# A change to a kernel

A Trainium2 kernel in raw Bass. Each change is traced through the code before it is run; then its result is given, and at the end why.

## The inputs

From the reference program:

~~~python
kernel_name = 'mk_adj_preln_d1_adj_r2_463647'
_drawn_inputs = setup_inputs
def setup_inputs(seed: int=0):
    np.random.seed(seed)
    _w = jnp.asarray
    def _rec_inputs():
        import jax
        import jax.numpy as jnp
        _gk = jax.random.key(seed)
        x = 7.22e-05 + 1 * jax.random.normal(jax.random.fold_in(_gk, 1), (64, 128, 256), jnp.float32)
        _w = (1.0 + jnp.arange(128, dtype=jnp.float32)) ** (-0.5)
        _w = _w / _w.mean()
        _pij = jnp.clip(0.03125 * _w[:, None] * _w[None, :], 0.0, 1.0)
        _a = jax.random.uniform(jax.random.fold_in(_gk, 2), (128, 128)) < _pij
        adj = _a.astype(jnp.int32)
        return (x, adj)
    x, adj = _rec_inputs()
    def _L0_gnn_setup():
        import jax, jax.numpy as jnp
        import numpy as np
        LEAKY_ALPHA = 0.01
        NEG_INF = -1000000000.0
        LN_EPS = 1e-05
        def _gat_heads(x, adj, W, a):
            O = W.shape[-1]
            Wh = jnp.einsum('bnf,hfo->bhno', x, W)
            f1 = jnp.einsum('bhno,ho->bhn', Wh, a[:, :O])
            f2 = jnp.einsum('bhno,ho->bhn', Wh, a[:, O:])
            e = f1[:, :, :, None] + f2[:, :, None, :]
            e = jnp.where(e > 0, e, LEAKY_ALPHA * e)
            e = jnp.where(adj[None, None] > 0, e, NEG_INF)
            attn = jax.nn.softmax(e, axis=-1)
            return jnp.einsum('bhnm,bhmo->bhno', attn, Wh)
        key = jax.random.key(seed)
        ks = jax.random.split(key, 10)
        B, N, F_in, F_hid, H, F_out, D_ff = (8, 1024, 256, 256, 4, 256, 256)
        s = 0.05
        return {'enc_inputs': jax.random.normal(ks[0], (B, N, F_in), jnp.float32), 'adj': jax.random.randint(ks[1], (N, N), 0, 2, jnp.int32), 'W_heads': jax.random.normal(ks[2], (H, F_in, F_hid), jnp.float32) * s, 'a_heads': jax.random.normal(ks[3], (H, 2 * F_hid), jnp.float32) * s, 'W_out': jax.random.normal(ks[4], (H * F_hid, F_out), jnp.float32) * s, 'a_out': jax.random.normal(ks[5], (2 * F_out,), jnp.float32) * s, 'w1': jax.random.normal(ks[6], (F_out, D_ff), jnp.float32) * s, 'b1': jnp.zeros((D_ff,), jnp.float32), 'w2': jax.random.normal(ks[7], (D_ff, F_out), jnp.float32) * s, 'b2': jnp.zeros((F_out,), jnp.float32), 'ln_gamma': jnp.ones((F_out,), jnp.float32), 'ln_beta': jnp.zeros((F_out,), jnp.float32)}
    _L0_gnn_all = _L0_gnn_setup()
    _L0_gnn_in = {k: v for k, v in _L0_gnn_all.items() if k in ('W_heads', 'a_heads', 'W_out', 'a_out', 'w1', 'b1', 'w2', 'b2', 'ln_gamma', 'ln_beta')}
    del _L0_gnn_all
    return {'x': x, 'adj': adj, 'L0_gnn_W_heads': _L0_gnn_in['W_heads'], 'L0_gnn_a_heads': _L0_gnn_in['a_heads'], 'L0_gnn_W_out': _L0_gnn_in['W_out'], 'L0_gnn_a_out': _L0_gnn_in['a_out'], 'L0_gnn_w1': _L0_gnn_in['w1'], 'L0_gnn_b1': _L0_gnn_in['b1'], 'L0_gnn_w2': _L0_gnn_in['w2'], 'L0_gnn_b2': _L0_gnn_in['b2'], 'L0_gnn_ln_gamma': _L0_gnn_in['ln_gamma'], 'L0_gnn_ln_beta': _L0_gnn_in['ln_beta']}
def setup_inputs(seed=0):
    import zlib
    import numpy as np
    out = dict(_drawn_inputs(seed))
    spreads = {'L0_gnn_b1': (0.0, 0.1),
     'L0_gnn_b2': (0.0, 0.1),
     'L0_gnn_ln_gamma': (1.0, 0.2),
     'L0_gnn_ln_beta': (0.0, 0.1)}
    factors = {}
    for name, (base, spread) in spreads.items():
        noise = np.random.default_rng([zlib.crc32(name.encode()), seed]).standard_normal(out[name].shape)
        drawn = base * np.exp(spread * noise) if base else spread * noise
        out[name] = jnp.asarray(drawn.astype(out[name].dtype))
    for name, factor in factors.items():
        out[name] = (out[name] * factor).astype(out[name].dtype)
    return out
~~~

## The kernel

This version passes the check below. Parts that the changes do not touch are left out, as marked.

~~~python
from contextlib import ExitStack
import concourse.bass as bass
from concourse import mybir
F32 = mybir.dt.float32
F32R = mybir.dt.float32r
I32 = mybir.dt.int32
ALU = mybir.AluOpType
ACT = mybir.ActivationFunctionType
AX_X = mybir.AxisListType.X
BIG = float(2.0 ** 100)
ALPHA = 0.01
EPS = 1e-5
def gat_block(nc, x, adj, W_heads, a_heads, W_out, a_out, w1, b1, w2, b2, gamma, beta, out):
    B, N, F = x.shape
    H, _, O = W_heads.shape
    P = 128
    assert N == P and F == O == 2 * P and H == 4
    PAIRS = B // 2
    KC = F // P
    HC = H * O // P
    WC = H * O + 2 * H
    G = 3
    GW = WC // G
    F1, F2 = H * O, H * O + H
    WO = O + 2
# ... lines 26 to 28 left out
    with ExitStack() as ctx:
        def sb(name, shape, dt=F32):
            return ctx.enter_context(nc.sbuf_tensor(name, [P] + shape, dt))
        def ps(name, banks):
            return ctx.enter_context(nc.psum_tensor(name, [P, banks, 512], F32))
        def sem(name):
            return ctx.enter_context(nc.semaphore(name))
# ... lines 36 to 52 left out
        ttr_out = sb("ttr_out", [O])
        b1_col = sb("b1_col", [KC])
        b2_b = sb("b2_b", [O])
        gamma_b = sb("gamma_b", [O])
# ... lines 57 to 102 left out
        oT_lo = sb("oT_lo", [KC, 2 * N], F32R)
        ff = sb("ff", [KC, 2 * N])
        ff_hi = sb("ff_hi", [KC, 2 * N], F32R)
        ff_lo = sb("ff_lo", [KC, 2 * N], F32R)
        y2 = sb("y2", [2, O])
        stats2 = sb("stats2", [2, 6])
# ... lines 109 to 122 left out
        ffn_ps = ps("ffn_ps", 1)
        at_v = at_ps[:, :, :].rearrange("p k c -> p (k c)")
        sc_v = sc_ps[:, :, :].rearrange("p k (h b m) -> p (k h) b m", h=2, b=2)
        sc_bank0, sc_bank1 = sc_ps[:, 0, :], sc_ps[:, 1, :]
        mix, ffn = mix_ps[:, 0, :], ffn_ps[:, 0, :]
        hT_bank = wh_ps[:, 0, :]
        def halves(bank):
            return bank.rearrange("p (a c) -> p a c", a=2)
# ... lines 131 to 149 left out
        w12_lo_set = sem("w12_lo_set")
# ... lines 151 to 207 left out
        oT_hi_set = sem("oT_hi_set")
        oT_lo_set = sem("oT_lo_set")
        ff1_done = sem("ff1_done")
        ff_set = sem("ff_set")
        ff_hi_set = sem("ff_hi_set")
        ff_lo_set = sem("ff_lo_set")
        ff2_done = sem("ff2_done")
        y2_set = sem("y2_set")
# ... lines 216 to 226 left out
        def exists(p):
            return 0 <= p < PAIRS if isinstance(p, int) else True
        def later(p, first):
            return p >= first if isinstance(p, int) else True
        def count(per_pair, p, k):
            return p * per_pair + k
        def loaded(p, par):
            return (p - par) * 8 + 16
        FIRST, LAST = 4, PAIRS - 3
        UNROLL = 2
        LOOPED = (LAST + 1 - FIRST) // UNROLL * UNROLL
        def periods(eng, period):
            for i in range(FIRST):
                period(i, i % 2)
            with eng.Fori(0, LOOPED // UNROLL) as it:
                for i in range(FIRST, FIRST + UNROLL):
                    period(it * UNROLL + i, i % 2)
            for i in range(FIRST + LOOPED, PAIRS + 3):
                period(i, i % 2)
        block = ctx.enter_context(nc.Block())
        @block.sync
        def _(sp):
# ... lines 249 to 257 left out
            sp.dma_start(w12_raw[:, 1, :, :], w2.rearrange("(c p) o -> p c o", p=P)).then_inc(w12_in, 16)
            sp.dma_start(b1_col[:, :], b1.rearrange("(c p) -> p c", p=P), allow_slow_non_contiguous=True).then_inc(rows_in, 16)
            for row, src in ((b2_b, b2), (gamma_b, gamma), (beta_b, beta)):
                sp.dma_start(row[:, :], src.rearrange("(u c) -> u c", u=1).to_broadcast([P, O])).then_inc(rows_in, 16)
            def period(i, par):
                if exists(i + 1):
                    p = i + 1
                    if later(p, 2):
                        sp.wait_ge(hn_set, count(1, p - 2, 1))
                    sp.dma_start(x_sb[:, 1 - par, :, :], x_pairs[p]).then_inc(x_in[1 - par], 16)
                if exists(i - 2):
                    p = i - 2
                    if later(p, 2):
                        sp.wait_ge(xrb_set, count(1, p - 2, 1))
                    sp.dma_start(xr[:, par, :, :], x_pairs[p]).then_inc(xr_in[par], 16)
                if exists(i - 3):
                    p = i - 3
                    sp.wait_ge(out_set, count(1, p, 1))
                    sp.dma_start(out_pairs[p], out_sb[:, :, :]).then_inc(stored, 16)
# ... lines 277 to 279 left out
        def _(pe):
            def product(dst, w_hi, w_lo, m_hi, m_lo, hi_ready=None, lo_ready=None):
                n = len(w_hi)
                for c in range(n):
                    pe.matmul(dst, w_hi[c], m_hi[c], start=(c == 0), stop=False)
                    pe.matmul(dst, w_hi[c], m_lo[c], start=False, stop=False)
                if lo_ready is not None:
                    lo_ready()
                for c in range(n):
                    last = pe.matmul(dst, w_lo[c], m_hi[c], start=False, stop=(c == n - 1))
                return last
            def transpose_h(p):
                pe.wait_ge(hn_set, count(1, p, 1))
                if later(p, 1):
                    pe.wait_ge(wh_set, count(6, p - 1, 5))
                for k in range(KC):
                    for b in range(2):
                        last = pe.transpose(hT_bank[:, (k * 2 + b) * N:(k * 2 + b + 1) * N],
                                            hn[:, b, k * P:(k + 1) * P], ident[:, :])
                last.then_inc(hT_done, 1)
# ... lines 300 to 314 left out
            def rows_of_f2(p):
                pe.wait_ge(f2_cols_set, count(1, p, 1))
                if later(p, 1):
                    pe.wait_ge(probT_set, count(2, p - 1, 1))
                for b in range(2):
                    last = pe.matmul(sc_bank0[:, b * N:(b + 1) * N], f2_cols[:, b, :], ident_r[:, :],
                                     start=True, stop=True)
                last.then_inc(f2_rows_done, 1)
            def spread_f2(p):
                pe.wait_ge(f2_rows_set, count(1, p, 1))
                if later(p, 1):
                    pe.wait_ge(probT_set, count(2, p - 1, 2))
                if isinstance(p, int) and p == 0:
                    pe.wait_ge(head_rows_set, 2)
                for h in range(H):
                    last = pe.matmul(sc_ps[:, h // 2, (h % 2) * 2 * N:(h % 2 + 1) * 2 * N], head_rows[:, h, :],
                                     f2_rows[:, :], start=True, stop=True)
                last.then_inc(f2_bcast_done, 1)
            def transpose_prob(p, b):
                pe.wait_ge(prob_set, count(2, p, b + 1))
                if b == 0 and later(p, 1):
                    pe.wait_ge(g_rows_set, count(1, p - 1, 1))
                pe.wait_ge(masked_set, count(2, p, 2))
                for h in range(H):
                    last = pe.transpose(sc_ps[:, b, h * N:(h + 1) * N], prob[:, b, h, :], ident[:, :])
                last.then_inc(probT_done, 1)
            def attend(p, b, par):
                pe.wait_ge(probT_set, count(2, p, b + 1))
                pe.wait_ge(wh_set, count(6, p, 6))
                if b == 1 or later(p, 1):
                    pe.wait_ge(y1_set, count(2, p, b))
                for c in range(HC):
                    last = pe.matmul(at_v[:, c * N:(c + 1) * N], wh[:, par, b, c * P:(c + 1) * P],
                                     probT[:, b, c // 2, :], start=True, stop=True)
                last.then_inc(at_done, 1)
            def project_out(p, b):
                pe.wait_ge(hc_hi_set, count(2, p, b + 1))
                if isinstance(p, int) and p == 0 and b == 0:
                    pe.wait_ge(wo_hi_set, 1)
                    pe.wait_ge(wo_lo_set, 1)
                if b == 0 and later(p, 1):
                    pe.wait_ge(probT2_set, count(1, p - 1, 1))
                if b == 1:
                    pe.wait_ge(wh2_set, count(2, p, 1))
                product(mix[:, 0:WO],
                        [hc_hi[:, b, c, :] for c in range(HC)], [hc_lo[:, b, c, :] for c in range(HC)],
                        [wo_hi[:, c, :] for c in range(HC)], [wo_lo[:, c, :] for c in range(HC)],
                        lo_ready=lambda: pe.wait_ge(hc_lo_set, count(2, p, b + 1))).then_inc(wo_done, 1)
            def rows_of_g(p):
                pe.wait_ge(g_cols_set, count(1, p, 1))
                if not isinstance(p, int) or p + 1 < PAIRS:
                    pe.wait_ge(masked_set, count(2, p + 1, 2))
                for b in range(2):
                    last = pe.matmul(sc_bank0[:, b * N:(b + 1) * N], g_cols[:, b, :], ident_r[:, :],
                                     start=True, stop=True)
                last.then_inc(g_rows_done, 1)
            def spread_g(p):
                pe.wait_ge(g_rows_set, count(1, p, 1))
                pe.wait_ge(wh2_set, count(2, p, 2))
                pe.matmul(mix[:, 0:2 * N], one_head_rows[:, :], g_rows[:, :],
                          start=True, stop=True).then_inc(g_bcast_done, 1)
            def transpose_prob2(p):
                pe.wait_ge(exp2_set, count(1, p, 1))
                pe.wait_ge(masked2_set, count(1, p, 1))
                for b in range(2):
                    last = pe.transpose(mix[:, b * N:(b + 1) * N], prob2[:, b, :], ident[:, :])
                last.then_inc(probT2_done, 1)
            def attend2(p):
                pe.wait_ge(probT2_set, count(1, p, 1))
                if later(p, 1):
                    pe.wait_ge(y2_set, count(1, p - 1, 1))
                for b in range(2):
                    last = pe.matmul(ffn[:, b * O:(b + 1) * O], probT2[:, b, :], wh2[:, b, 0:O],
                                     start=True, stop=True)
                last.then_inc(at2_done, 1)
            def transpose_o(p):
                pe.wait_ge(o2_set, count(1, p, 1))
                for k in range(KC):
                    for b in range(2):
                        last = pe.transpose(ffn[:, (k * 2 + b) * N:(k * 2 + b + 1) * N],
                                            o2[:, b, k * P:(k + 1) * P], ident[:, :])
                last.then_inc(oT_done, 1)
            def feed_forward1(p):
                pe.wait_ge(oT_hi_set, count(1, p, 1))
                pe.wait_ge(oT_lo_set, count(1, p, 1))
                if isinstance(p, int) and p == 0:
                    pe.wait_ge(w12_hi_set, 1)
                    pe.wait_ge(w12_lo_set, 1)
                for c in range(KC):
                    cols = slice(c * P, (c + 1) * P)
                    last = product(ffn[:, c * 2 * N:(c + 1) * 2 * N],
                                   [w12_hi[:, 0, k, cols] for k in range(KC)], [w12_lo[:, 0, k, cols] for k in range(KC)],
                                   [oT_hi[:, k, :] for k in range(KC)], [oT_lo[:, k, :] for k in range(KC)])
                last.then_inc(ff1_done, 1)
            def feed_forward2(p):
                pe.wait_ge(ff_hi_set, count(1, p, 1))
                pe.wait_ge(ff_lo_set, count(1, p, 1))
                for b in range(2):
                    t = slice(b * N, (b + 1) * N)
                    last = product(ffn[:, b * O:(b + 1) * O],
                                   [ff_hi[:, c, t] for c in range(KC)], [ff_lo[:, c, t] for c in range(KC)],
                                   [w12_hi[:, 1, c, :] for c in range(KC)], [w12_lo[:, 1, c, :] for c in range(KC)])
                last.then_inc(ff2_done, 1)
            pe.wait_ge(ident_set, 1)
            transpose_h(0)
            pe.wait_ge(ident_r_set, 1)
            def period(i, par):
                N_, A, B_, C = exists(i + 1), exists(i), exists(i - 1), exists(i - 2)
                if A:
                    project(i, 0, 0)
                if C:
                    spread_g(i - 2)
                if A:
                    project(i, 0, 1)
                if B_:
                    transpose_prob(i - 1, 0)
                if A:
                    project(i, 0, 2)
                if B_:
                    transpose_prob(i - 1, 1)
                    attend(i - 1, 0, 1 - par)
                if C:
                    transpose_prob2(i - 2)
                if A:
                    project(i, 1, 0)
                    project(i, 1, 1)
                if C:
                    attend2(i - 2)
                if A:
                    project(i, 1, 2)
                if N_:
                    transpose_h(i + 1)
                if B_:
                    attend(i - 1, 1, 1 - par)
                if A:
                    rows_of_f2(i)
                if C:
                    transpose_o(i - 2)
                if B_:
                    project_out(i - 1, 0)
                if A:
                    spread_f2(i)
                if C:
                    feed_forward1(i - 2)
                if B_:
                    project_out(i - 1, 1)
                if C:
                    feed_forward2(i - 2)
                if B_:
                    rows_of_g(i - 1)
            periods(pe, period)
        @block.scalar
        def _(act):
            def h_hi(p):
                act.wait_ge(hT_done, count(1, p, 1))
                if later(p, 1):
                    act.wait_ge(wh_done, count(6, p - 1, 6))
                act.activation(hT_hi[:, :, :].rearrange("p k t -> p (k t)"), hT_bank, ACT.Relu).then_inc(hT_hi_set, 1)
            def normalize1(p, par):
                act.wait_ge(nbias1_set, count(1, p, 1))
                if later(p, 1):
                    act.wait_ge(hT_done, count(1, p - 1, 1))
                for b in range(2):
                    last = act.activation(hn[:, b, :], x_sb[:, par, b, :], ACT.Identity,
                                          bias=nbias1[:, b:b + 1], scale=rstd1[:, b:b + 1])
                last.then_inc(hn_set, 1)
            def normalize2(p):
                act.wait_ge(nbias2_set, count(1, p, 1))
                if later(p, 1):
                    act.wait_ge(yg_set, count(1, p - 1, 1))
                for b in range(2):
                    last = act.activation(yn[:, b, :], y2[:, b, :], ACT.Identity,
                                          bias=nbias2[:, b:b + 1], scale=rstd2[:, b:b + 1])
                last.then_inc(yn_set, 1)
            normalize1(0, 0)
            act.wait_ge(wh_in, 16 * (KC + 1))
            for g in range(G):
                if g == 1:
                    h_hi(0)
                if g == G - 1:
                    act.wait_ge(wa_set, 2 * H * KC)
                c = slice(g * GW, (g + 1) * GW)
                act.copy(wh_hi[:, :, c], wh_raw[:, :, c]).then_inc(wh_hi_set, 1)
            def copy_projection(p, b, g, par):
                act.wait_ge(wh_done, count(6, p, 3 * b + g + 1))
                if later(p, 2) and b == 0 and g == 0:
                    act.wait_ge(at_done, count(2, p - 2, 2))
                act.copy(wh[:, par, b, g * GW:(g + 1) * GW], wh_ps[:, (3 * b + g) % 2, 0:GW]).then_inc(wh_set, 1)
            def softmax_exp(p, b, heads):
                if heads[0] == 0:
                    act.wait_ge(nshift_set, count(2, p, b + 1))
                    act.wait_ge(leaky_set, count(2, p, b + 1))
                    if later(p, 1):
                        act.wait_ge(probT_done, count(2, p - 1, b + 1))
                for h in heads:
                    last = act.activation(prob[:, b, h, :], masked[:, b, h, :], ACT.Exp,
                                          bias=nshift[:, b, h:h + 1], accum_out=psum_row[:, b, h:h + 1])
                if heads[-1] == H - 1:
                    last.then_inc(exp_set, 1)
            def softmax_exp2(p):
                act.wait_ge(nshift2_set, count(1, p, 1))
                act.wait_ge(leaky2_set, count(1, p, 1))
                if later(p, 1):
                    act.wait_ge(probT2_done, count(1, p - 1, 1))
                for b in range(2):
                    last = act.activation(prob2[:, b, :], masked2[:, b, :], ACT.Exp,
                                          bias=nshift2[:, b:b + 1], accum_out=psum_row2[:, b:b + 1])
                last.then_inc(exp2_set, 1)
            def copy_probT(p, b):
                act.wait_ge(probT_done, count(2, p, b + 1))
                if later(p, 1):
                    act.wait_ge(at_done, count(2, p - 1, b + 1))
                act.copy(probT[:, b, :, :].rearrange("p h m -> p (h m)"), sc_ps[:, b, :]).then_inc(probT_set, 1)
            def copy_probT2(p):
                act.wait_ge(probT2_done, count(1, p, 1))
                if later(p, 1):
                    act.wait_ge(at2_done, count(1, p - 1, 1))
                act.copy(probT2[:, :, :].rearrange("p b m -> p (b m)"), mix[:, 0:2 * N]).then_inc(probT2_set, 1)
            def elu_exp(p, b):
                act.wait_ge(at_done, count(2, p, b + 1))
                if later(p, 1):
                    act.wait_ge(y1_set, count(2, p - 1, b + 1))
                act.activation(e1[:, b, :], at_v, ACT.Exp).then_inc(e1_set, 1)
            def hc_hi_part(p, b):
                act.wait_ge(y1_set, count(2, p, b + 1))
                if later(p, 1):
                    act.wait_ge(wo_done, count(2, p - 1, b + 1))
                act.copy(hc_hi[:, b, :, :].rearrange("p c n -> p (c n)"), y1[:, b, :]).then_inc(hc_hi_set, 1)
            def elu_exp2(p):
                act.wait_ge(at2_done, count(1, p, 1))
                act.wait_ge(pinv2_set, count(1, p, 1))
                for b in range(2):
                    last = act.activation(e2[:, b, :], ffn[:, b * O:(b + 1) * O], ACT.Exp, scale=pinv2[:, b:b + 1])
                last.then_inc(e2_set, 1)
            def copy_f2_rows(p):
                act.wait_ge(f2_rows_done, count(1, p, 1))
                if later(p, 1):
                    act.wait_ge(f2_bcast_done, count(1, p - 1, 1))
                act.copy(f2_rows[:, :], sc_bank0[:, 0:2 * N]).then_inc(f2_rows_set, 1)
            def copy_g_rows(p):
                act.wait_ge(g_rows_done, count(1, p, 1))
                if later(p, 1):
                    act.wait_ge(g_bcast_done, count(1, p - 1, 1))
                act.copy(g_rows[:, :], sc_bank0[:, 0:2 * N]).then_inc(g_rows_set, 1)
            def copy_projection2(p, b):
                act.wait_ge(wo_done, count(2, p, b + 1))
                if later(p, 1):
                    act.wait_ge(at2_done, count(1, p - 1, 1))
                act.copy(wh2[:, b, :], mix[:, 0:WO]).then_inc(wh2_set, 1)
            def oT_hi_part(p):
                act.wait_ge(oT_done, count(1, p, 1))
                if later(p, 1):
                    act.wait_ge(ff1_done, count(1, p - 1, 1))
                act.copy(oT_hi[:, :, :].rearrange("p k t -> p (k t)"), ffn).then_inc(oT_hi_set, 1)
            def ff_relu(p):
                act.wait_ge(ff1_done, count(1, p, 1))
                if isinstance(p, int) and p == 0:
                    act.wait_ge(rows_in, 64)
                if later(p, 1):
                    act.wait_ge(ff_lo_set, count(1, p - 1, 1))
                for c in range(KC):
                    last = act.activation(ff[:, c, :], ffn[:, c * 2 * N:(c + 1) * 2 * N], ACT.Relu,
                                          bias=b1_col[:, c:c + 1])
                last.then_inc(ff_set, 1)
                act.wait_ge(ff_set, count(1, p, 1))
                if later(p, 1):
                    act.wait_ge(ff2_done, count(1, p - 1, 1))
                act.copy(ff_hi[:, :, :].rearrange("p c t -> p (c t)"),
                         ff[:, :, :].rearrange("p c t -> p (c t)")).then_inc(ff_hi_set, 1)
            def period(i, par):
                N_, A, B_, C, D = (exists(i + 1), exists(i), exists(i - 1), exists(i - 2), exists(i - 3))
                if A:
                    copy_projection(i, 0, 0, par)
                    copy_projection(i, 0, 1, par)
                if B_:
                    copy_probT(i - 1, 0)
                if A:
                    copy_projection(i, 0, 2, par)
                if B_:
                    copy_probT(i - 1, 1)
                if C:
                    softmax_exp2(i - 2)
                if B_:
                    elu_exp(i - 1, 0)
                if C:
                    copy_probT2(i - 2)
                if A:
                    copy_projection(i, 1, 0, par)
                if N_:
                    normalize1(i + 1, 1 - par)
                if A:
                    copy_projection(i, 1, 1, par)
                if C:
                    elu_exp2(i - 2)
                if A:
                    copy_projection(i, 1, 2, par)
                if B_:
                    hc_hi_part(i - 1, 0)
                if N_:
                    h_hi(i + 1)
                if B_:
                    elu_exp(i - 1, 1)
                if A:
                    copy_f2_rows(i)
                if C:
                    oT_hi_part(i - 2)
                if D:
                    normalize2(i - 3)
                if B_:
                    copy_projection2(i - 1, 0)
                    hc_hi_part(i - 1, 1)
                if C:
                    ff_relu(i - 2)
                if A:
                    softmax_exp(i, 0, (0, 1))
                if B_:
                    copy_projection2(i - 1, 1)
                if A:
                    softmax_exp(i, 0, (2, 3))
                if B_:
                    copy_g_rows(i - 1)
                if A:
                    softmax_exp(i, 1, (0, 1, 2, 3))
                if isinstance(i, int) and i == 0:
                    act.wait_ge(wo_in, 32)
                    act.wait_ge(woa_set, 2 * HC)
                    act.copy(wo_hi[:, :, :], wo_raw[:, :, :]).then_inc(wo_hi_set, 1)
                    act.wait_ge(w12_in, 32)
                    act.copy(w12_hi[:, :, :, :], w12_raw[:, :, :, :]).then_inc(w12_hi_set, 1)
            periods(act, period)
        @block.vector
        def _(dve):
            def statistics1(p, par):
                dve.wait_ge(x_in[par], loaded(p, par))
                for b in range(2):
                    last = dve.bn_stats(stats1[:, b, :], x_sb[:, par, b, :])
                last.then_inc(stats1_set, 1)
            def aggregate1():
                for b in range(2):
                    last = dve.bn_aggr(mv1[:, b, :], stats1[:, b, :])
                last.then_inc(mv1_set, 1)
            def h_lo(p):
                dve.wait_ge(hT_hi_set, count(1, p, 1))
                dve.scalar_tensor_tensor(hT_lo[:, :, :].rearrange("p k t -> p (k t)"), hT_bank, 0.0,
                                         hT_hi[:, :, :].rearrange("p k t -> p (k t)").bitcast(F32),
                                         ALU.max, ALU.subtract).then_inc(hT_lo_set, 1)
            def split_f2(p, par):
                dve.wait_ge(wh_set, count(6, p, 6))
                if later(p, 1):
                    dve.wait_ge(f2_rows_done, count(1, p - 1, 1))
                f2 = wh[:, par, :, F2:F2 + H]
                dve.tensor_copy(f2_cols[:, :, 0:H], f2).then_inc(f2_hi_set, 1)
                dve.wait_ge(f2_hi_set, count(1, p, 1))
                dve.tensor_tensor(f2_cols[:, :, H:2 * H], f2, f2_cols[:, :, 0:H].bitcast(F32),
                                  ALU.subtract).then_inc(f2_cols_set, 1)
            def mask_f2(p, b):
                dve.wait_ge(f2_bcast_done, count(1, p, 1))
                if later(p, 1):
                    dve.wait_ge(exp_set, count(2, p - 1, b + 1))
                dve.tensor_tensor(masked[:, b, :, :], sc_v[:, :, b, :],
                                  mask[:, :].rearrange("p (h m) -> p h m", h=1).to_broadcast([P, H, N]),
                                  ALU.add).then_inc(masked_set, 1)
            def max_f2(p, b):
                dve.wait_ge(masked_set, count(2, p, b + 1))
                dve.tensor_reduce(nmax_f2[:, b, :], masked[:, b, :, :], AX_X, ALU.max,
                                  negate=True).then_inc(nmax_f2_set, 1)
            def shift(p, b, par):
                dve.wait_ge(nmax_f2_set, count(2, p, b + 1))
                dve.tensor_tensor(nmax_s[:, b, :], nmax_f2[:, b, :], wh[:, par, b, F1:F1 + H],
                                  ALU.subtract).then_inc(nmax_s_set, 1)
                dve.wait_ge(nmax_s_set, count(2, p, b + 1))
                dve.scalar_tensor_tensor(nshift[:, b, :], nmax_s[:, b, :], ALPHA, nmax_s[:, b, :],
                                         ALU.mult, ALU.min).then_inc(nshift_set, 1)
            def leaky(p, b):
                dve.wait_ge(score_set, count(2, p, b + 1))
                s = score[:, b, :, :].rearrange("p h m -> p (h m)")
                dve.scalar_tensor_tensor(masked[:, b, :, :].rearrange("p h m -> p (h m)"), s, ALPHA, s,
                                         ALU.mult, ALU.max).then_inc(leaky_set, 1)
            def invert_sums(p, b):
                dve.wait_ge(exp_set, count(2, p, b + 1))
                dve.reciprocal(pinv[:, b, :], psum_row[:, b, :]).then_inc(pinv_set, 1)
            def clip_exp(p, b):
                dve.wait_ge(e1_set, count(2, p, b + 1))
                dve.tensor_scalar(e1[:, b, :], e1[:, b, :], 1.0, -1.0, ALU.min, ALU.add).then_inc(e1m_set, 1)
            def elu(p, b):
                dve.wait_ge(e1m_set, count(2, p, b + 1))
                dve.tensor_tensor(y1[:, b, :], at_v, e1[:, b, :], ALU.max).then_inc(y1_set, 1)
            def hc_lo_part(p, b):
                dve.wait_ge(hc_hi_set, count(2, p, b + 1))
                if later(p, 1):
                    dve.wait_ge(wo_done, count(2, p - 1, b + 1))
                dve.tensor_tensor(hc_lo[:, b, :, :].rearrange("p c n -> p (c n)"), y1[:, b, :],
                                  hc_hi[:, b, :, :].rearrange("p c n -> p (c n)").bitcast(F32),
                                  ALU.subtract).then_inc(hc_lo_set, 1)
            def split_g(p):
                dve.wait_ge(wh2_set, count(2, p, 2))
                if later(p, 1):
                    dve.wait_ge(g_rows_done, count(1, p - 1, 1))
                f2 = wh2[:, :, O + 1:O + 2]
                dve.tensor_copy(g_cols[:, :, 0:1], f2).then_inc(g_hi_set, 1)
                dve.wait_ge(g_hi_set, count(1, p, 1))
                dve.tensor_tensor(g_cols[:, :, 1:2], f2, g_cols[:, :, 0:1].bitcast(F32),
                                  ALU.subtract).then_inc(g_cols_set, 1)
            def scores2(p):
                dve.wait_ge(g_bcast_done, count(1, p, 1))
# ... lines 720 to 727 left out
                dve.tensor_tensor(nmax_s2[:, :], nmax_f22[:, :], wh2[:, :, O],
                                  ALU.subtract).then_inc(nmax_s2_set, 1)
                dve.wait_ge(nmax_s2_set, count(1, p, 1))
                dve.scalar_tensor_tensor(nshift2[:, :], nmax_s2[:, :], ALPHA, nmax_s2[:, :],
                                         ALU.mult, ALU.min).then_inc(nshift2_set, 1)
            def leaky2(p):
                dve.wait_ge(score2_set, count(1, p, 1))
                s = score2[:, :, :].rearrange("p b m -> p (b m)")
                dve.scalar_tensor_tensor(masked2[:, :, :].rearrange("p b m -> p (b m)"), s, ALPHA, s,
                                         ALU.mult, ALU.max).then_inc(leaky2_set, 1)
            def invert_sums2(p):
                dve.wait_ge(exp2_set, count(1, p, 1))
                dve.reciprocal(pinv2[:, :], psum_row2[:, :]).then_inc(pinv2_set, 1)
            def elu2(p):
                dve.wait_ge(e2_set, count(1, p, 1))
                e = e2[:, :, :].rearrange("p b o -> p (b o)")
                dve.tensor_scalar(e, e, 1.0, -1.0, ALU.min, ALU.add).then_inc(e2m_set, 1)
                dve.wait_ge(e2m_set, count(1, p, 1))
                if later(p, 1):
                    dve.wait_ge(o2b_set, count(1, p - 1, 1))
                    dve.wait_ge(oT_done, count(1, p - 1, 1))
                for b in range(2):
                    last = dve.scalar_tensor_tensor(o2[:, b, :], ffn[:, b * O:(b + 1) * O], pinv2[:, b:b + 1],
                                                    e2[:, b, :], ALU.mult, ALU.max)
                last.then_inc(o2_set, 1)
            def oT_lo_part(p):
                dve.wait_ge(oT_hi_set, count(1, p, 1))
                dve.tensor_tensor(oT_lo[:, :, :].rearrange("p k t -> p (k t)"), ffn,
                                  oT_hi[:, :, :].rearrange("p k t -> p (k t)").bitcast(F32),
                                  ALU.subtract).then_inc(oT_lo_set, 1)
            def add_residual(p):
                dve.wait_ge(ff2_done, count(1, p, 1))
                dve.wait_ge(o2b_set, count(1, p, 1))
                dve.tensor_tensor(y2[:, :, :].rearrange("p b o -> p (b o)"), ffn,
                                  o2b[:, :, :].rearrange("p b o -> p (b o)"), ALU.add).then_inc(y2_set, 1)
            def statistics2(p):
                dve.wait_ge(y2_set, count(1, p, 1))
                for b in range(2):
                    last = dve.bn_stats(stats2[:, b, :], y2[:, b, :])
                last.then_inc(stats2_set, 1)
            def aggregate2():
                for b in range(2):
                    last = dve.bn_aggr(mv2[:, b, :], stats2[:, b, :])
                last.then_inc(mv2_set, 1)
            def project_a(dst, weights, a_row):
                return dve.tensor_tensor_reduce(ttr_out[:, :], weights, a_row, 1.0, 0.0, ALU.mult, ALU.add, dst)
# ... lines 774 to 780 left out
            for k in range(KC):
                for h in range(H):
                    for half, col in ((0, F1), (1, F2)):
# ... lines 784 to 787 left out
                        n += 1
            h_lo(0)
            for g in range(G):
                c = slice(g * GW, (g + 1) * GW)
# ... lines 792 to 794 left out
                dve.tensor_tensor(wh_lo[:, :, c], wh_raw[:, :, c], wh_hi[:, :, c].bitcast(F32),
                                  ALU.subtract).then_inc(wh_lo_set, 1)
            dve.wait_ge(adj_in, 16)
            dve.tensor_scalar(mask[:, :], adj_sb[:, :], 0, -BIG, ALU.is_le, ALU.mult).then_inc(mask_set, 1)
            for h in range(H):
                last = dve.tensor_tensor(head_rows[:, h, :], ident[:, h:h + 1].to_broadcast([P, P]),
                                         ident[:, H + h:H + h + 1].to_broadcast([P, P]), ALU.add)
            last.then_inc(head_rows_set, 1)
            dve.tensor_tensor(one_head_rows[:, :], ident[:, 0:1].to_broadcast([P, P]),
                              ident[:, 1:2].to_broadcast([P, P]), ALU.add).then_inc(head_rows_set, 1)
            dve.wait_ge(mask_set, 1)
            dve.wait_ge(cols_zero, 2)
            def prepare_layer2():
                dve.wait_ge(wo_in, 32)
                n = 0
                for c in range(HC):
                    for half in range(2):
                        if n:
                            dve.wait_ge(woa_set, n)
                        project_a(wo_raw[:, c, O + half:O + half + 1], wo_raw[:, c, 0:O],
                                  a_out_b[:, half * O:(half + 1) * O]).then_inc(woa_set, 1)
                        n += 1
                dve.wait_ge(woa_set, n)
                dve.wait_ge(wo_hi_set, 1)
                dve.tensor_tensor(wo_lo[:, :, :], wo_raw[:, :, :], wo_hi[:, :, :].bitcast(F32),
                                  ALU.subtract).then_inc(wo_lo_set, 1)
                dve.wait_ge(w12_hi_set, 1)
                dve.tensor_tensor(w12_lo[:, :, :, :].rearrange("p a k o -> p (a k o)"),
                                  w12_raw[:, :, :, :].rearrange("p a k o -> p (a k o)"),
                                  w12_hi[:, :, :, :].rearrange("p a k o -> p (a k o)").bitcast(F32),
                                  ALU.subtract).then_inc(w12_lo_set, 1)
            def period(i, par):
                N_, A, B_, C, D = (exists(i + 1), exists(i), exists(i - 1), exists(i - 2), exists(i - 3))
                if B_:
                    invert_sums(i - 1, 1)
                if C:
                    scores2(i - 2)
                if D:
                    add_residual(i - 3)
                if C:
                    leaky2(i - 2)
                if D:
                    statistics2(i - 3)
                if N_:
                    statistics1(i + 1, 1 - par)
                if D:
                    dve.wait_ge(stats2_set, count(1, i - 3, 1))
                if N_:
                    dve.wait_ge(stats1_set, count(1, i + 1, 1))
                if C:
                    invert_sums2(i - 2)
                if N_:
                    aggregate1()
                if D:
                    aggregate2()
                if B_:
                    clip_exp(i - 1, 0)
                    elu(i - 1, 0)
                if C:
                    elu2(i - 2)
                if A:
                    split_f2(i, par)
                if B_:
                    hc_lo_part(i - 1, 0)
                if N_:
                    h_lo(i + 1)
                if B_:
                    clip_exp(i - 1, 1)
                    elu(i - 1, 1)
                if C:
                    oT_lo_part(i - 2)
                if A:
                    mask_f2(i, 0)
                    mask_f2(i, 1)
                if B_:
                    hc_lo_part(i - 1, 1)
                if A:
                    max_f2(i, 0)
                    shift(i, 0, par)
                    leaky(i, 0)
                    max_f2(i, 1)
                    shift(i, 1, par)
                if B_:
                    split_g(i - 1)
                if A:
                    leaky(i, 1)
                    invert_sums(i, 0)
                if isinstance(i, int) and i == 0:
                    prepare_layer2()
            periods(dve, period)
        @block.gpsimd
        def _(pool):
            def scale_and_bias(mv, veps, nmean, r, nbias, mv_set, veps_set, rstd_set, nbias_set, p):
                pool.wait_ge(mv_set, count(1, p, 1))
                pool.tensor_tensor(nmean[:, :], mv[:, :, 0], neg_one[:, :], ALU.mult)
                pool.tensor_tensor(veps[:, :], mv[:, :, 1], eps_row[:, :], ALU.add).then_inc(veps_set, 1)
                pool.wait_ge(veps_set, count(1, p, 1))
                pool.tensor_tensor(r[:, :], veps[:, :], neg_half[:, :], ALU.pow).then_inc(rstd_set, 1)
                pool.wait_ge(rstd_set, count(1, p, 1))
                pool.tensor_tensor(nbias[:, :], nmean[:, :], r[:, :], ALU.mult).then_inc(nbias_set, 1)
            def ff_lo_part(p):
                pool.wait_ge(ff_hi_set, count(1, p, 1))
                if later(p, 1):
                    pool.wait_ge(ff2_done, count(1, p - 1, 1))
                pool.tensor_tensor(ff_lo[:, :, :].rearrange("p c t -> p (c t)"),
                                   ff[:, :, :].rearrange("p c t -> p (c t)"),
                                   ff_hi[:, :, :].rearrange("p c t -> p (c t)").bitcast(F32),
                                   ALU.subtract).then_inc(ff_lo_set, 1)
            def normalize_prob(p, b):
                pool.wait_ge(pinv_set, count(2, p, b + 1))
                pool.tensor_tensor(prob[:, b, :, :], prob[:, b, :, :],
                                   pinv[:, b, :].rearrange("p (h m) -> p h m", m=1).to_broadcast([P, H, N]),
                                   ALU.mult).then_inc(prob_set, 1)
            def add_f1(p, b, par):
                pool.wait_ge(masked_set, count(2, p, b + 1))
                pool.tensor_tensor(score[:, b, :, :], masked[:, b, :, :],
                                   wh[:, par, b, F1:F1 + H].rearrange("p (h m) -> p h m", m=1).to_broadcast([P, H, N]),
                                   ALU.add).then_inc(score_set, 1)
            def add_f1_layer2(p):
                pool.wait_ge(masked2_set, count(1, p, 1))
                pool.tensor_tensor(score2[:, :, :], masked2[:, :, :], wh2[:, :, O:O + 1].to_broadcast([P, 2, N]),
                                   ALU.add).then_inc(score2_set, 1)
            def add_b2(p):
                pool.wait_ge(o2_set, count(1, p, 1))
                if later(p, 1):
                    pool.wait_ge(y2_set, count(1, p - 1, 1))
                pool.tensor_tensor(o2b[:, :, :], o2[:, :, :],
                                   b2_b[:, :].rearrange("p (b o) -> p b o", b=1).to_broadcast([P, 2, O]),
                                   ALU.add).then_inc(o2b_set, 1)
            def add_beta(p, par):
                pool.wait_ge(xr_in[par], loaded(p, par))
                pool.tensor_tensor(xrb[:, :, :], xr[:, par, :, :],
                                   beta_b[:, :].rearrange("p (b o) -> p b o", b=1).to_broadcast([P, 2, O]),
                                   ALU.add).then_inc(xrb_set, 1)
            def finish(p):
                pool.wait_ge(yn_set, count(1, p, 1))
                pool.tensor_tensor(yg[:, :, :], yn[:, :, :],
                                   gamma_b[:, :].rearrange("p (b o) -> p b o", b=1).to_broadcast([P, 2, O]),
                                   ALU.mult).then_inc(yg_set, 1)
                pool.wait_ge(yg_set, count(1, p, 1))
                pool.wait_ge(xrb_set, count(1, p, 1))
                if later(p, 1):
                    pool.wait_ge(stored, count(16, p - 1, 16))
                pool.tensor_tensor(out_sb[:, :, :], yg[:, :, :], xrb[:, :, :], ALU.add).then_inc(out_set, 1)
            pool.memset(neg_half[:, :], -0.5).then_inc(neg_set, 1)
            pool.memset(eps_row[:, :], EPS).then_inc(neg_set, 1)
            pool.memset(neg_one[:, :], -1.0).then_inc(neg_set, 1)
            pool.memset(ident[:, :], 0.0).then_inc(ident_zero, 1)
            pool.wait_ge(ident_zero, 1)
            pool.affine_select(out=ident[:, :], in_=ident[:, :], compare_op=ALU.not_equal, fill=1.0, base=0,
                               pattern=[[-1, P]], channel_multiplier=1).then_inc(ident_set, 1)
            pool.wait_ge(neg_set, 3)
            scale_and_bias(mv1, veps1, nmean1, rstd1, nbias1, mv1_set, veps1_set, rstd1_set, nbias1_set, 0)
            pool.memset(f2_cols[:, :, :].bitcast(F32), 0.0).then_inc(cols_zero, 1)
            pool.memset(g_cols[:, :, :].bitcast(F32), 0.0).then_inc(cols_zero, 1)
            pool.wait_ge(rows_in, 64)
            def period(i, par):
                N_, A, B_, C, D = (exists(i + 1), exists(i), exists(i - 1), exists(i - 2), exists(i - 3))
                if B_:
                    normalize_prob(i - 1, 1)
                if C:
                    add_f1_layer2(i - 2)
                if N_:
                    scale_and_bias(mv1, veps1, nmean1, rstd1, nbias1, mv1_set, veps1_set, rstd1_set, nbias1_set, i + 1)
                if D:
                    scale_and_bias(mv2, veps2, nmean2, rstd2, nbias2, mv2_set, veps2_set, rstd2_set, nbias2_set, i - 3)
                    add_beta(i - 3, 1 - par)
                if C:
                    add_b2(i - 2)
                if D:
                    finish(i - 3)
                if A:
                    add_f1(i, 0, par)
                if C:
                    ff_lo_part(i - 2)
                if A:
                    add_f1(i, 1, par)
                    normalize_prob(i, 0)
            periods(pool, period)
_INS = ['x', 'adj', 'L0_gnn_W_heads', 'L0_gnn_a_heads', 'L0_gnn_W_out', 'L0_gnn_a_out', 'L0_gnn_w1', 'L0_gnn_b1',
        'L0_gnn_w2', 'L0_gnn_b2', 'L0_gnn_ln_gamma', 'L0_gnn_ln_beta']
def kernel(**inputs):
# ... lines 977 to 981 left out
    for name in _INS:
        a = np.ascontiguousarray(inputs[name])
        arrays[f"in_{name}"] = a
        args.append(nc.dram_tensor(f"in_{name}", a.shape, mybir.dt.from_np(a.dtype), kind="ExternalInput").ap())
    out = nc.dram_tensor("out_0", inputs['x'].shape, F32, kind="ExternalOutput").ap()
# ... lines 987 to 990 left out
~~~

## The check

Each version is built for the chip and then run in the instruction-level simulator with its race detector on. The run must end, and the outputs must be finite and agree with the reference within bounds. A version can fail by a data race, a semaphore race, a deadlock, NaN or inf, wrong values, a read of memory that it has not written, or a refusal by the build. The simulator fills memory that was never written with NaN and refuses most reads of bytes that still belong to an earlier tile.

## Change 1, to the kernel above

~~~diff
--- before.py
+++ after.py
@@ -407,8 +407,8 @@
                                    [oT_hi[:, k, :] for k in range(KC)], [oT_lo[:, k, :] for k in range(KC)])
                 last.then_inc(ff1_done, 1)
             def feed_forward2(p):
-                pe.wait_ge(ff_hi_set, count(1, p, 1))
-                pe.wait_ge(ff_lo_set, count(1, p, 1))
+                pe.wait_ge(ff_hi_set, count(KC, p, KC))
+                pe.wait_ge(ff_lo_set, count(KC, p, KC))
                 for b in range(2):
                     t = slice(b * N, (b + 1) * N)
                     last = product(ffn[:, b * O:(b + 1) * O],
@@ -567,20 +567,19 @@
                     act.wait_ge(ff1_done, count(1, p - 1, 1))
                 act.copy(oT_hi[:, :, :].rearrange("p k t -> p (k t)"), ffn).then_inc(oT_hi_set, 1)
             def ff_relu(p):
-                act.wait_ge(ff1_done, count(1, p, 1))
                 if isinstance(p, int) and p == 0:
                     act.wait_ge(rows_in, 64)
                 if later(p, 1):
-                    act.wait_ge(ff_lo_set, count(1, p - 1, 1))
+                    act.wait_ge(ff_lo_set, count(KC, p - 1, KC))
+                act.wait_ge(ff1_done, count(1, p, 1))
                 for c in range(KC):
-                    last = act.activation(ff[:, c, :], ffn[:, c * 2 * N:(c + 1) * 2 * N], ACT.Relu,
-                                          bias=b1_col[:, c:c + 1])
-                last.then_inc(ff_set, 1)
-                act.wait_ge(ff_set, count(1, p, 1))
+                    act.activation(ff[:, c, :], ffn[:, c * 2 * N:(c + 1) * 2 * N], ACT.Relu,
+                                   bias=b1_col[:, c:c + 1]).then_inc(ff_set, 1)
                 if later(p, 1):
                     act.wait_ge(ff2_done, count(1, p - 1, 1))
-                act.copy(ff_hi[:, :, :].rearrange("p c t -> p (c t)"),
-                         ff[:, :, :].rearrange("p c t -> p (c t)")).then_inc(ff_hi_set, 1)
+                for c in range(KC):
+                    act.wait_ge(ff_set, count(KC, p, c + 1))
+                    act.copy(ff_hi[:, c, :], ff[:, c, :]).then_inc(ff_hi_set, 1)
             def period(i, par):
                 N_, A, B_, C, D = (exists(i + 1), exists(i), exists(i - 1), exists(i - 2), exists(i - 3))
                 if A:
@@ -610,27 +609,25 @@
                     copy_projection(i, 1, 2, par)
                 if B_:
                     hc_hi_part(i - 1, 0)
+                if D:
+                    normalize2(i - 3)
+                if B_:
+                    elu_exp(i - 1, 1)
+                if A:
+                    copy_f2_rows(i)
+                if C:
+                    oT_hi_part(i - 2)
                 if N_:
                     h_hi(i + 1)
                 if B_:
-                    elu_exp(i - 1, 1)
-                if A:
-                    copy_f2_rows(i)
-                if C:
-                    oT_hi_part(i - 2)
-                if D:
-                    normalize2(i - 3)
-                if B_:
                     copy_projection2(i - 1, 0)
                     hc_hi_part(i - 1, 1)
                 if C:
                     ff_relu(i - 2)
-                if A:
-                    softmax_exp(i, 0, (0, 1))
                 if B_:
                     copy_projection2(i - 1, 1)
                 if A:
-                    softmax_exp(i, 0, (2, 3))
+                    softmax_exp(i, 0, (0, 1, 2, 3))
                 if B_:
                     copy_g_rows(i - 1)
                 if A:
@@ -856,13 +853,12 @@
                     split_f2(i, par)
                 if B_:
                     hc_lo_part(i - 1, 0)
-                if N_:
-                    h_lo(i + 1)
                 if B_:
                     clip_exp(i - 1, 1)
+                if C:
+                    oT_lo_part(i - 2)
+                if B_:
                     elu(i - 1, 1)
-                if C:
-                    oT_lo_part(i - 2)
                 if A:
                     mask_f2(i, 0)
                     mask_f2(i, 1)
@@ -876,6 +872,8 @@
                     shift(i, 1, par)
                 if B_:
                     split_g(i - 1)
+                if N_:
+                    h_lo(i + 1)
                 if A:
                     leaky(i, 1)
                     invert_sums(i, 0)
@@ -893,13 +891,12 @@
                 pool.wait_ge(rstd_set, count(1, p, 1))
                 pool.tensor_tensor(nbias[:, :], nmean[:, :], r[:, :], ALU.mult).then_inc(nbias_set, 1)
             def ff_lo_part(p):
-                pool.wait_ge(ff_hi_set, count(1, p, 1))
                 if later(p, 1):
                     pool.wait_ge(ff2_done, count(1, p - 1, 1))
-                pool.tensor_tensor(ff_lo[:, :, :].rearrange("p c t -> p (c t)"),
-                                   ff[:, :, :].rearrange("p c t -> p (c t)"),
-                                   ff_hi[:, :, :].rearrange("p c t -> p (c t)").bitcast(F32),
-                                   ALU.subtract).then_inc(ff_lo_set, 1)
+                for c in range(KC):
+                    pool.wait_ge(ff_hi_set, count(KC, p, c + 1))
+                    pool.tensor_tensor(ff_lo[:, c, :], ff[:, c, :], ff_hi[:, c, :].bitcast(F32),
+                                       ALU.subtract).then_inc(ff_lo_set, 1)
             def normalize_prob(p, b):
                 pool.wait_ge(pinv_set, count(2, p, b + 1))
                 pool.tensor_tensor(prob[:, b, :, :], prob[:, b, :, :],
~~~

### Trace

1. Diff, hunk by hunk.
 - `feed_forward2`: waits on `ff_hi_set` and `ff_lo_set` become `count(KC, p, KC)`.
 - `ff_relu`: the `ff1_done` wait moves behind the others; `ff_set` and `ff_hi_set` get one increment per chunk `c`; the `ff_hi` copy is split.
 - ACT period: `normalize2(i - 3)` goes ahead of `elu_exp(i - 1, 1)`; `h_hi(i + 1)` goes behind `oT_hi_part(i - 2)`; `softmax_exp(i, 0, ...)` becomes one call after `copy_projection2(i - 1, 1)`.
 - DVE period: `oT_lo_part` goes ahead of `elu(i - 1, 1)`; `h_lo(i + 1)` goes from before `clip_exp(i - 1, 1)` to after `split_g(i - 1)`. It reads `hT_bank`, which is bank 0 of `wh_ps`.
 - `ff_lo_part`: per-chunk waits and increments.

2. Counts. F = 256 and P = 128 give KC = 2; B = 64 gives PAIRS = 32. Per pair, `ff_set`, `ff_hi_set` and `ff_lo_set` each rise by 2. At p = 0 the chunk waits are 1 and 2, and the PE waits for 2 and 2. At p = 10 they are 21 and 22, and the PE waits for 22. At p = 31 they are 63 and 64. The reuse wait `ff_lo_set >= count(KC, p - 1, KC)` is 2p, exactly the previous total. Each semaphore has one incrementing engine, so which increments meet value 2p+1? The sole producer issues chunk 0 before chunk 1, and the Trainium skill states that the ScalarE queue is strict FIFO. Every printed waiter was changed to the new scale. Consistent.

3. Data in the feed-forward chunks.
 - Could ACT read a chunk of `ff` before it lands? `act.wait_ge(ff_set, count(KC, p, c + 1))` stands before each copy.
 - Could Pool read `ff[:, c, :]` or `ff_hi[:, c, :]` early? `pool.wait_ge(ff_hi_set, count(KC, p, c + 1))` covers both, since the copy follows the relu.
 - Overwriting `ff` of p-1: its readers are the ACT copies and Pool, and `ff_lo_set` at 2p follows both.
 - Overwriting `ff_hi`: Pool is covered by the same wait, the PE by `ff2_done` of p-1, still ahead of the copy loop.
 - Overwriting `ff_lo`: Pool keeps its `ff2_done` wait.
 - `feed_forward2` overwrites the ffn bank that the relus read. Both `ff_hi` increments follow their relus, so 2p+2 closes that.
 The slices stay in SBUF for Pool, with equal shapes [128, 256], and the `bitcast(F32)` on the F32R operand is kept.

4. Moving `ff1_done` behind `rows_in` and `ff_lo_set`: it still precedes the read of `ffn`. The earlier waits are on the setup DMAs and on the previous pair's Pool work, and neither needs this feed-forward.

5. `normalize2(i - 3)` earlier: can its producer depend on later ACT work? It waits for `nbias2_set`, from Pool after `normalize_prob(i - 1, 1)`, `add_f1_layer2(i - 2)` and `scale_and_bias` for i+1 and i-3. Those need the head of the DVE period through `aggregate2`, which needs `exp2_set` from `softmax_exp2(i - 2)`, earlier on ACT. The `yg_set` wait for i-4 belongs to the prior Pool period. No cycle. Who protects `y2` and `nbias2` from the next pair? `add_residual` of pair i-2 waits for `ff2_done` of i-2, which needs `ff_relu(i - 2)`, after `normalize2(i - 3)` on ACT. That order still holds.

6. `h_hi(i + 1)` later. ACT items now ahead of it, besides `normalize2(i - 3)` of step 5: `elu_exp(i - 1, 1)` needs `attend(i - 1, 1)`; `copy_f2_rows(i)` needs `rows_of_f2(i)`; `oT_hi_part(i - 2)` needs `transpose_o(i - 2)`. On the PE all follow `transpose_h(i + 1)`, which needs only `hn_set` and the fifth `wh_set` of pair i, both earlier on ACT. `attend(i - 1, 1)` needs `elu(i - 1, 0)` and `transpose_o` needs `elu2`, both earlier on the DVE and no longer behind `h_lo`. None of these needs `hT_hi`. Closed.

7. DVE swap: `oT_lo_part(i - 2)` before `elu(i - 1, 1)`. It waits for `oT_hi_set`, which ACT reaches after `elu_exp(i - 1, 1)` and `copy_f2_rows(i)`. `rows_of_f2(i)` needs `split_f2(i)`, earlier on the DVE. Nothing there waits for `y1_set` of (i-1, 1); that is first needed by `hc_hi_part(i - 1, 1)`, later on ACT. `elu` keeps its own `e1m_set` wait. No cycle.

8. `h_lo(i + 1)` behind `split_g(i - 1)`: `split_g` needs `copy_projection2(i - 1, 1)`, hence `project_out(i - 1, 1)`, which needs `hc_lo_part(i - 1, 1)`, earlier on the DVE. ACT before that copy passes `ff_relu(i - 2)`, needing `feed_forward1(i - 2)`; its `oT_lo_part` is also earlier. The former softmax between was moved behind the copy, and its `leaky(i, 0)` stands before `split_g`. Pool's `ff_lo_part(i - 2)` needs `ff_relu(i - 2)`, and `add_f1(i, 0)` is ahead of it. No wait points back. Period 0 lacks B_ and C; `h_lo(1)` follows `shift(0, 1)` and `h_hi(1)` is ahead of the period-0 layer-2 setup. The last call is h_lo(31) at i = 30.

9. Does the later `h_lo` race on bank 0? `hT_lo` itself is safe: `hT_hi_set` follows `wh_done` for all six projections of pair i. The next writer of bank 0 is `project(i + 1, 0, 0)`, whose body is left out. Did the old position order it through `rows_of_g(i - 1)`, by way of `g_cols_set`? That path is lost now. Yet in period 0 there was never any `rows_of_g`, and `spread_f2(0)` waits for an ACT copy not dependent on `h_lo(1)`. So before the change nothing printed ordered `project(1, 0, 0)` behind `h_lo(1)`'s read of the bank. As that version passed a race detector, the ordering must come from the hidden body, most simply a wait on `hT_lo_set` before the first matmul. This is an inference, not a printed line. The later `transpose_h(i + 2)` waits for `wh_set` of the fifth projection, which consumes `hT_lo`.

10. Softmax merge: `heads[0] == 0` and `heads[-1] == H - 1` both hold for (0, 1, 2, 3), so both waits and one `exp_set` increment remain. `copy_projection2(i - 1, 1)` keeps its `wo_done` and `at2_done` waits.

11. Weighing: the counts agree, no engine order closes a cycle, and each reuse has its wait. The riskiest access is the delayed `h_lo` read of `hT_bank` against `project(i + 1, 0, 0)`. It rests on the ordering derived in step 9, while `dve.wait_ge(hT_hi_set, count(1, p, 1))` closes its own inputs. The forecast is a pass, with the hidden projection body as the remaining doubt.

Verdict before the run: it passes the check (chance of passing: 87 in 100).

### Result

The version passed the check.

## Why change 1 passed

A near version failed with a data race:

~~~text
PsumBankConflict: PSUM bank conflict (core 0): Activation READ(ffn_ps) and the earlier PE WRITE(ffn_ps) both use PSUM bank 7, partitions 0-31, and nothing orders them: the earlier instruction is PE instruction #285 and engine Activation is only synchronized with PE instructions through #279.
Prior Instruction I-526 :  PE Matmult out=[dt.float32@ffn_ps_set+256:[[512, 128], [1, 256]]] in=[dt.float32r@oT_hi_set+256:[[512, 128], [1, 256]], dt.float32r@w12_lo_set+384:[[1024, 128], [1, 128]]] start_tensor_calc=False stop_tensor_calc=True tile_size=(128, 128) tile_position=(0, 0)  update:S[ff1_done]++1
[cut]
~~~

From that version to this one (the hunks that bear on the fault; 3 others are left out):

~~~diff
--- before.py
+++ after.py
@@ -406,5 +406,5 @@
                                    [w12_hi[:, 0, k, cols] for k in range(KC)], [w12_lo[:, 0, k, cols] for k in range(KC)],
                                    [oT_hi[:, k, :] for k in range(KC)], [oT_lo[:, k, :] for k in range(KC)])
-                    last.then_inc(ff1_done, 1)
+                last.then_inc(ff1_done, 1)
             def feed_forward2(p):
                 pe.wait_ge(ff_hi_set, count(KC, p, KC))
@@ -572,6 +572,6 @@
                 if later(p, 1):
                     act.wait_ge(ff_lo_set, count(KC, p - 1, KC))
+                act.wait_ge(ff1_done, count(1, p, 1))
                 for c in range(KC):
-                    act.wait_ge(ff1_done, count(KC, p, c + 1))
                     act.activation(ff[:, c, :], ffn[:, c * 2 * N:(c + 1) * 2 * N], ACT.Relu,
                                    bias=b1_col[:, c:c + 1]).then_inc(ff_set, 1)
~~~

The easiest place to break was the chunking of `ff_relu`. It gives each of the two relus, which were already separate instructions, its own `ff_set` increment, and it splits the `ff_hi` copy and Pool's subtraction. Yet `act.wait_ge(ff1_done, count(1, p, 1))` still stands before the whole `for c in range(KC)` loop, and `last.then_inc(ff1_done, 1)` follows both products in `feed_forward1`. No relu therefore reads `ffn` until both column halves are written.

The near version incremented `ff1_done` per chunk and waited for `count(KC, p, c + 1)` inside the loop. Its message names a PE write at `ffn_ps_set+256`, using `w12_lo_set+384`, that updates `ff1_done`: the last matmul of chunk 1. The unordered Activation read of bank 7 is the chunk-0 relu, on columns 0 to 255: Activation is synchronized through #279, six PE instructions before #285, each chunk's product is six matmuls, and no other Activation read of `ffn` falls between the two increments. The columns are disjoint, but chunk 1 fills columns 256 to 511 of the same 512-column bank.

The deciding rule comes from the message and agrees with the Trainium skill on PSUM: two engines may not touch one bank and quadrant at once, even at different columns. Once read out, the chunks are SBUF data, ordered by `ff_set`, `ff_hi_set` and `ff_lo_set` with counts scaled by KC = 2. The two versions also differ in three hunks that are not printed here; those differences alone were not run.

On a chip. No chip run of this version is shown, and a pass in the simulator leaves that open.

The trace in hindsight. The forecast was right. Steps 2 to 4 decided the feed-forward part: counts of 2 per pair, and `ff1_done` ahead of the `ffn` read. No conclusion proved false here, but two details were wrong. Step 6 says that `elu(i - 1, 0)` and `elu2` are "no longer behind `h_lo`", yet both stood ahead of `h_lo(i + 1)` before the change too. Step 10 speaks of "both waits", yet from the second pair on `softmax_exp` has three, the third being the reuse wait on `probT_done`; it remains as well. Step 4 was thin: it did not note that `ff1_done` is incremented only after both chunks, nor that both chunks share one bank, which is the fact the near version violates. Step 9 rested on the left-out body of `project`, inferring its ordering from period 0 of the passing kernel. The pass shows the simulator found no conflict for the delayed `h_lo`, and no cycle from the reordered periods; it does not show which hidden line orders `project` behind `h_lo`.

To carry over. When a consumer of a PSUM result is split into column chunks, check that its wait covers every matmul into that bank and quadrant that is not itself held behind the read, not only the chunk being read.
